# A change to a kernel

A Trainium2 kernel in raw Bass. Each change is traced through the code before it is run; then its result is given, and at the end why.

## The inputs

From the reference program:

~~~python
kernel_name = 'mk_perceiver_d1_seqx_r2_4f2c6f'
~~~

The reference program's inputs, by name, type and shape:

~~~text
x: float32 [8, 128, 512]
ctx_768: float32 [8, 2048, 384]
mask_BxS2_bk0: bool [8, 2048]
L0_xattn_W_q: float32 [512, 512]
L0_xattn_W_k: float32 [384, 512]
L0_xattn_W_v: float32 [384, 512]
L0_xattn_W_o: float32 [512, 512]
L0_xattn_b_o: float32 [512]
L0_attn_Wq: float32 [512, 1024]
L0_attn_Wkv: float32 [512, 2048]
L0_attn_Wo: float32 [1024, 512]
L0_ffn_w_gate: float32 [2048, 512]
L0_ffn_w_up: float32 [2048, 512]
L0_ffn_w_down: float32 [512, 2048]
~~~

## The kernel

This version passes the check below. Parts that the changes do not touch are left out, as marked.

~~~python
from contextlib import ExitStack
import concourse.bass as bass
from concourse import mybir
ALU = mybir.AluOpType
ACT = mybir.ActivationFunctionType
F32 = mybir.dt.float32
F32R = mybir.dt.float32r
BF16 = mybir.dt.bfloat16
I32 = mybir.dt.int32
U8 = mybir.dt.uint8
AX_X = mybir.AxisListType.X
P = 128
# ... lines 13 to 17 left out
START = 3
def kernel_body(nc, x, ctx_768, mask, xa_wq, xa_wk, xa_wv, xa_wo, xa_bo,
                                at_wq, at_wkv, at_wo, w_gate, w_up, w_down, out):
    B, N, D = x.shape
    S, CD = ctx_768.shape[1:]
    DK, CK = D // P, CD // P
    H, DH = xa_wq.shape[1] // 64, 64
    HD2 = at_wq.shape[1]
    PAIRS = HD2 // P
    OK = HD2 // P
# ... lines 28 to 32 left out
    G = N // 16
    PIECE = 1024
    SCALE = 1.0 / 8.0
    assert (N, D, B, H, DH, G, PAIRS) == (P, 512, 8, 8, 64, 8, 8)
    x_mid_dram = nc.dram_tensor("x_mid_dram", [B, N, D], F32, kind="Internal").ap()
    code_dram = nc.dram_tensor("code_dram", [1, B], I32, kind="Internal").ap()
    tern_dram = nc.dram_tensor("tern_dram", [G, P, 3 * PIECE], BF16, kind="Internal").ap()
    with ExitStack() as ctx:
        def sb(name, shape, dt=F32):
            return ctx.enter_context(nc.sbuf_tensor(name, shape, dt))
        ident = sb("ident", [P, P])
        ident_b = sb("ident_b", [P, P], BF16)
# ... lines 45 to 88 left out
        def at(name, kib, *dims, dt=F32):
            return nc.alloc_sbuf_tensor_at(name, [P, *dims], dt, offset=BASE + 1024 * kib)
        class Split:
            def __init__(self, name, kib, *dims):
                size = 4
                for d in dims:
                    size *= d
                self.hi = at(name + "_hi", kib, *dims, dt=F32R)
                self.lo = at(name + "_lo", kib + size // 1024, *dims, dt=F32R)
        x_all = at("x_all", 0, B, D)
# ... lines 99 to 103 left out
        kT = Split("kT", 100, DK, CHUNK)
        qT = Split("qT", 116, DK, P)
        onT = Split("onT", 120, DK, P)
        cx = at("cx", 124, CT, CD)
        v_sb = at("v_sb", 130, CT, D)
        probs = at("probs", 138, H, CHUNK)
        pT = at("pT", 154, 2, CHUNK)
        xo = at("xo", 158, D)
        xn_c = at("xn_c", 160, D)
        on_c = at("on_c", 162, D)
        o_all = at("o_all", 164, B, D)
        qT_all = at("qT_all", 180, DK, B * P)
        bo = at("bo", 196, D)
        wq = Split("wq", 164, DK, D)
        xnT_a = Split("xnT_a", 100, 2, D)
        xn_a = at("xn_a", 88, 2, D)
        q_a = at("q_a", 92, 2, D)
        wq_raw = at("wq_raw", 138, DK, D)
        wk_raw = at("wk_raw", 146, CK, D)
        wv_raw = at("wv_raw", 130, CK, D)
        wo_raw = at("wo_raw", 108, DK, D)
        mask_all = at("mask_all", 158, S, dt=U8)
        wv2_raw = at("wv2_raw", 180, DK, HD2)
        wv2 = Split("wv2", 88, DK, HD2)
        lnT_g = Split("lnT_g", 48, 2, D)
        absw = [at("absw0", 56, 3, PIECE), at("absw1", 68, 3, PIECE)]
        v_all = at("v_all", 124, G, HD2)
        wo2 = Split("wo2", 48, OK, D)
        wo2_raw = at("wo2_raw", 0, D)
        tern = at("tern", 2, 3 * PIECE, dt=BF16)
        o_T = at("o_T", 88, PAIRS, G * P)
# ... lines 135 to 138 left out
        p2 = [[p2_even[:, 0, :], p2_even[:, 1, :]], [p2_odd0[:], p2_odd1[:]]]
        pT2 = at("pT2", 168, 2, 512)
        wqk_raw = at("wqk_raw", 8, 2 * DK, P)
        wqk_even = Split("wqk_even", 80, 2 * DK, P)
        wqk_odd_hi = at("wqk_odd_hi", 12, 2 * DK, P, dt=F32R)
        wqk_odd_lo = at("wqk_odd_lo", 120, 2 * DK, P, dt=F32R)
        wqk_hi_of = [wqk_even.hi, wqk_odd_hi]
        wqk_lo_of = [wqk_even.lo, wqk_odd_lo]
# ... lines 147 to 160 stand in the diff
        bank_b = [b[:, :].bitcast(BF16) for b in bank]
        key_bank = [bank[0], bank[1], bank[2], bank[0]]
        value_bank = [bank[2], bank[0], bank[1], bank[2]]
        started = {}
        def sems(engine, names):
            made = [ctx.enter_context(nc.semaphore(n)) for n in names.split()]
            if engine:
# ... lines 168 to 176 stand in the diff
            "pe", "xnT_ps q_ps qT_ps cxT_ps kT_ps s_ps v_ps pT_ps pv_ps onT_ps lnT_ps xo_ps v2_ps mean_ps qk_ps "
            "s2_ps pT2_ps o2_ps y2_ps wT_ps xqT_ps g_ps u_ps hqT_ps y_ps")
        (wq_hi, wk_hi, wo_hi, xnT_hi, q_done, qT_hi, cxT_hi, kT_hi, v_done, p_done, alpha_done, pT_act, onT_hi, lnT_hi, xo_done,
         wv2_hi, lnTg_done, v2_act, wqk_hi, qT2_done, p2_done, pT2_act, tern_rounded, wo2_hi, oT_hi, wT_act,
         xq_done, xqT_done, sg_done, h_round, hq_done, hqT_done, y_scaled) = sems(
            "act", "wq_hi wk_hi wo_hi xnT_hi q_done qT_hi cxT_hi kT_hi v_done p_done alpha_done pT_act onT_hi lnT_hi xo_done "
            "wv2_hi lnTg_done v2_act wqk_hi qT2_done p2_done pT2_act tern_rounded wo2_hi oT_hi wT_act "
            "xq_done xqT_done sg_done h_round hq_done hqT_done y_scaled")
        (code_made, code_packed, flag_step, ln_step, var_a, xn_a_done, wq_lo, xnT_lo, qTall_done, unseen_done,
         qT_lo, bias_done, cxT_lo, kT_lo, cmax_done, negm_done, shift_done, update_step, l_done, pT_dve, o_done,
         rinv_done, on_done, onT_lo, lnT_lo, ln_step_c, var_c, xn_c_done, wv2_lo, absw_done, v2_dve, asum_done, mean_step,
         wscale_done, wqk_lo, kT2_done, amax2_done, nmax2_done, pT2_dve, rsum2_done, o2_done, tern_clipped, tern_done,
         wo2_lo, oT_lo, x2_done, wT_dve, ln_step_f, var_f, xr_done, h_done, habs_step, hscale_done, h_clip) = sems(
# ... lines 190 to 192 left out
            "wscale_done wqk_lo kT2_done amax2_done nmax2_done pT2_dve rsum2_done o2_done tern_clipped tern_done "
            "wo2_lo oT_lo x2_done wT_dve ln_step_f var_f xr_done h_done habs_step hscale_done h_clip")
        (rstd_a, wv_hi, w_lo, zeroed, biased, x_mid, rstd_c, pn_done, rstd_f, scales_done, down_scaled, y_done) = sems(
            "pool", "rstd_a wv_hi w_lo zeroed biased x_mid rstd_c pn_done rstd_f scales_done down_scaled y_done")
# ... lines 197 to 215 left out
        UNITS = 2 * PAIRS
        def of_groups(t, j, half):
            return t[:, j, 4 * half:4 * half + 4]
# ... lines 219 to 231 left out
        def tile_of(t, n):
            return t[:, bass.ds(within(n), 1), :].rearrange("p a d -> p (a d)")
# ... lines 234 to 239 left out
        def _(sp):
# ... lines 241 to 253 left out
            turned, read = sp.alloc_register("sp_turned"), sp.alloc_register("sp_read")
            sp.reg_mov(turned, START)
            sp.reg_mov(read, START)
            def load_chunk(first_key):
# ... lines 258 to 265 left out
                sp.dma_start(mask_row[:], mask_v[:, bass.ds(first_key, CHUNK)]).then_inc(mrow_in, 16)
# ... lines 267 to 275 left out
            sp.dma_start(wv2_raw[:], wkv_v[:, :, HD2:2 * HD2]).then_inc(wv2_in, 16)
            with sp.Fori(0, B) as b:
                sp.wait_ge(x_mid, START + b + 1)
                sp.dma_start(x_mid_dram[bass.ds(b, 1)].rearrange("a p d -> p (a d)"), tile_of(x_all, b)).then_inc(x_mid_out, 16)
            sp.wait_ge(lnT_lo, START + B)
            sp.wait_ge(x_mid_out, 16 * B)
            for g in range(G):
                if g >= 2:
                    sp.wait_ge(absw_done, START + g - 1)
                to = absw[g % 2]
                sp.dma_start(to[:, 0, :].rearrange("p (t i) -> p t i", t=2), gate_v[g]).then_inc(absw_in[g % 2], 16)
                sp.dma_start(to[:, 1, :].rearrange("p (t i) -> p t i", t=2), up_v[g]).then_inc(absw_in[g % 2], 16)
                sp.dma_start(to[:, 2, :].rearrange("p (t i) -> p t i", t=DK), down_v[g]).then_inc(absw_in[g % 2], 16)
                if g == 0:
                    sp.dma_start(wqk_raw[:, 0:DK, :], wq2_v[:, :, 0:P]).then_inc(wqk_in, 16)
                    sp.dma_start(wqk_raw[:, DK:2 * DK, :], wkv_v[:, :, 0:P]).then_inc(wqk_in, 16)
            def load_weights(piece, slot):
                to, piece = tern_raw[:, bass.ds(slot, 1), :].rearrange("p a n -> p (a n)"), bass.ds(piece, 1)
                for w, (view, t) in enumerate(((gate_v, 2), (up_v, 2), (down_v, DK))):
                    sp.dma_start(to[:, w * PIECE:(w + 1) * PIECE].rearrange("p (t i) -> p t i", t=t),
                                 view[piece].rearrange("a p t i -> p (a t) i")).then_inc(traw_in, 16)
            def pair_weights(column):
                sp.dma_start(wqk_raw[:, 0:DK, :], wq2_v[:, :, bass.ds(column, P)]).then_inc(wqk_in, 16)
                sp.dma_start(wqk_raw[:, DK:2 * DK, :], wkv_v[:, :, bass.ds(column, P)]).then_inc(wqk_in, 16)
            sp.wait_ge(wv2_lo, START + DK)
            load_weights(0, 0)
            sp.dma_start(wo2_raw[:], at_wo[0:P, :]).then_inc(wo2_in, 16)
            sp.wait_ge(traw_in, 48)
# ... lines 304 to 306 left out
            with sp.Fori(1, PAIRS - 1) as m:
                row, column, made = sp.snap(m * P), sp.snap(m * P + P), sp.snap(m - 1)
                ahead, slot, pieces_in = sp.snap(m + 1), sp.snap((m + 1) & 1), sp.snap(48 * (m + 1))
                sp.wait_ge(wqk_lo, START + m + 1)
                pair_weights(column)
                sp.wait_ge(wo2_lo, START + m)
                sp.dma_start(wo2_raw[:], at_wo[bass.ds(row, P), :]).then_inc(wo2_in, 16)
                sp.wait_ge(traw_in, pieces_in)
                sp.wait_ge(tern_done, START + m)
                sp.dma_start(tern_dram[bass.ds(made, 1)].rearrange("a p n -> p (a n)"), tern[:]).then_inc(tern_out, 16)
                load_weights(ahead, slot)
            sp.wait_ge(wo2_lo, START + PAIRS - 1)
# ... lines 319 to 342 stand in the diff
                sp.wait_ge(y_done, START + g + 1)
                sp.dma_start(out[:, bass.ds(first, 16), :],
                             x_all[:, bass.ds(tile, 1), :].rearrange("p a d -> p (a d)")).then_inc(y_out, 16)
            sp.wait_ge(y_out, 16 * G)
        @block.gpsimd
        def _(pool):
            start(pool, "pool")
            nc.gpsimd.memset(ident[:], 0.0).then_inc(const_step, 1)
            nc.gpsimd.memset(ident_b[:], 0.0).then_inc(const_step, 1)
            nc.gpsimd.memset(onehot[:], 0.0).then_inc(const_step, 1)
            nc.gpsimd.memset(block_mask[:], 0.0).then_inc(const_step, 1)
            nc.gpsimd.memset(ones[:], 1.0).then_inc(consts, 1)
            nc.gpsimd.memset(ones_b[:], 1.0).then_inc(consts, 1)
            nc.gpsimd.memset(neg_half[:], -0.5).then_inc(const_step, 1)
            for c in range(NC):
                nc.gpsimd.memset(weight4[:, c:c + 1], float(1 << c)).then_inc(consts, 1)
            for b in range(B):
                nc.gpsimd.memset(weight16[:, b:b + 1], float(2 ** (NC * (b % 4)))).then_inc(const_step, 1)
            pool.wait_ge(const_step, 5 + B)
            nc.gpsimd.memset(block_mask[0:16, :], -BIG).then_inc(const_step, 1)
            for m in (ident, ident_b):
                nc.gpsimd.affine_select(out=m[:], in_=m[:], compare_op=ALU.not_equal, fill=1.0, base=0,
                                        pattern=[[-1, P]], channel_multiplier=1).then_inc(consts, 1)
            v = onehot[0:16, :].rearrange("k (a q) -> k a q", q=16)
            nc.gpsimd.affine_select(out=v, in_=v, compare_op=ALU.not_equal, fill=1.0, base=0,
                                    pattern=[[0, P // 16], [-1, 16]], channel_multiplier=1).then_inc(consts, 1)
            pool.wait_ge(const_step, 6 + B)
            v = block_mask[0:16, :].rearrange("k (a q) -> k a q", q=16)
            nc.gpsimd.affine_select(out=v, in_=v, compare_op=ALU.not_equal, fill=0.0, base=0,
                                    pattern=[[0, CHUNK // 16], [-1, 16]], channel_multiplier=1).then_inc(consts, 1)
            def rsqrt(b, var, done):
                pool.wait_ge(var, START + b + 1)
                nc.gpsimd.tensor_tensor(rstd[:, bass.ds(within(b), 1)], var_eps[:, bass.ds(within(b), 1)], neg_half[:, 0:1], ALU.pow).then_inc(done, 1)
            def residual(b):
                pool.wait_ge(xo_done, START + b + 1)
                nc.gpsimd.tensor_tensor(settled_p[:], ones[:, 0:1], ones[:, 0:1], ALU.mult)
                nc.gpsimd.tensor_tensor(tile_of(x_all, b), tile_of(x_all, b), xo[:], ALU.add).then_inc(x_mid, 1)
# ... lines 380 to 382 left out
            def weights_low(raw, to):
                nc.gpsimd.tensor_tensor(to.lo[:], raw[:], f32(to.hi[:]), ALU.subtract).then_inc(w_lo, 1)
# ... lines 385 to 399 left out
            for b in range(B):
                nc.gpsimd.tensor_tensor(x_all[:, b, :], x_all[:, b, :], bo[:], ALU.add).then_inc(biased, 1)
# ... lines 402 to 448 left out
        def _(pe):
            start(pe, "pe")
            mm, tr = nc.tensor.matmul, nc.tensor.transpose
            def product(to, left, right, nk, waits=None):
                n = 0
                for a, b in (("hi", "hi"), ("lo", "hi"), ("hi", "lo")):
                    for k in range(nk):
                        if waits:
                            waits(a, b, k)
                        last = mm(to, left(k, a), right(k, b), start=(n == 0), stop=(n == 3 * nk - 1))
                        n += 1
                return last
            def part(split, which):
                return split.hi if which == "hi" else split.lo
            pe.wait_ge(consts, 10)
            def turn_x1(t, u):
                pe.wait_ge(xn_a_done, START + 2 * t + u + 1)
                pe.wait_ge(xnT_lo, START + 2 * t + u - 1)
                for k in range(DK):
                    last = tr(bank[u][:, k * P:(k + 1) * P], xn_a[:, u, k * P:(k + 1) * P], ident[:])
# ... lines 469 to 482 left out
            def turn_queries(t, u):
                pe.wait_ge(q_done, START + 2 * t + u + 1)
                pe.wait_ge(qTall_done, START + 2 * t + u - 1)
                for k in range(DK):
                    last = tr(bank[4 + u][:, k * P:(k + 1) * P], q_a[:, u, k * P:(k + 1) * P], ident[:])
# ... lines 488 to 506 left out
            def turn_context(n):
                pe.wait_ge(cx_in, 16 * n + 16)
                for i in range(CK):
                    pe.wait_ge(v_done, START + CT * n - CK + i + 1)
                    for t in range(CT):
                        last = tr(bank[i][:, t * P:(t + 1) * P], cx[:, t, i * P:(i + 1) * P], ident[:])
# ... lines 513 to 530 left out
            def chunk(b, n):
                ahead = pe.snap(n + 1)
                def scores(h):
# ... lines 534 to 541 left out
                    to = bank[3 + h % 2][:]
                    mm(to, ones_b[:], bias_row[:], start=True, stop=False)
                    for a, c in (("hi", "hi"), ("hi", "lo"), ("lo", "hi")):
                        last = mm(to, part(qT, a)[o:o + DH, h // 2, :], part(kT, c)[o:o + DH, h // 2, :],
                                  start=False, stop=(a == "lo"))
                    last.then_inc(s_ps, 1)
                def turn(h):
# ... lines 549 to 554 left out
                    for t in range(CT):
                        last = tr(bank[5 + h % 2][:, t * P:(t + 1) * P], probs[:, h, t * P:(t + 1) * P], ident[:])
                    last.then_inc(pT_ps, 1)
                def attend(h):
# ... lines 559 to 563 left out
                    for t in range(CT):
                        last = mm(bank[7][:, h * DH:(h + 1) * DH], pT[:, h % 2, t * P:(t + 1) * P],
# ... lines 566 to 590 left out
            def turn_output(b):
                pe.wait_ge(on_done, START + b + 1)
                for k in range(DK):
                    last = tr(bank[5][:, k * P:(k + 1) * P], on_c[:, k * P:(k + 1) * P], ident[:])
                last.then_inc(onT_ps, 1)
            def turn_norm(b):
                pe.wait_ge(xn_c_done, START + b + 1)
                pe.wait_ge(lnT_lo, START + b)
                for k in range(DK):
                    last = tr(bank[6][:, k * P:(k + 1) * P], xn_c[:, k * P:(k + 1) * P], ident[:])
                last.then_inc(lnT_ps, 1)
            def project_output(b):
                pe.wait_ge(xo_done, START + b)
                n = 0
                for a, c in (("hi", "hi"), ("hi", "lo"), ("lo", "hi")):
                    pe.wait_ge(onT_lo if a == "lo" else onT_hi, START + b + 1)
                    for k in range(DK):
                        last = mm(bank[7][:], part(onT, a)[:, k, :], part(wo, c)[:, k, :], start=(n == 0), stop=(n == 3 * DK - 1))
# ... lines 609 to 631 left out
            with pe.Fori(0, G // 2) as t:
                for u in range(2):
# ... lines 634 to 636 left out
                    for half in range(2):
                        product(bank[2 * u + half][:], lambda k, w: part(lnT_g, w)[:, u, k * P:(k + 1) * P],
                                lambda k, w: part(wv2, w)[:, k, half * 512:half * 512 + 512], DK).then_inc(v2_ps, 1)
# ... lines 640 to 643 left out
            def project(u, which):
                m, half = u // 2, u % 2
# ... lines 646 to 649 left out
                product(bank[which][:], lambda k, w: (wqk_hi_of if w == "hi" else wqk_lo_of)[m % 2][:, which * DK + k, :],
                        lambda k, w: part(ln_T, w)[:, k, half * 512:half * 512 + 512], DK).then_inc(qk_ps, 1)
            def scores2(u):
                half = u % 2
# ... lines 654 to 659 left out
                for g in range(4):
                    for j in range(2):
                        o = DH * j
                        last = mm(bank[2 + j][:, g * P:(g + 1) * P], qT2[o:o + DH, half, g * P:(g + 1) * P],
                                  kT2[o:o + DH, half, g * P:(g + 1) * P], start=False, stop=(g == 3))
                        if g == 3:
                            last.then_inc(s2_ps, 1)
            def turn2(u):
                for j in range(2):
                    pe.wait_ge(pn_done, START + 2 * u + j + 1)
                    if u:
                        pe.wait_ge(pT2_dve if j else pT2_act, START + u)
                    for g in range(4):
                        last = tr(bank[4 + j][:, g * P:(g + 1) * P], p2[u % 2][j][:, g * P:(g + 1) * P], ident[:])
                    last.then_inc(pT2_ps, 1)
            def attend2(u):
                m, half = u // 2, u % 2
                pe.wait_ge(pT2_act, START + u + 1)
                pe.wait_ge(pT2_dve, START + u + 1)
                if u >= 2:
                    pe.wait_ge(o2_done, START + u - 1)
                for g in range(4):
                    for j in range(2):
                        o = DH * j
                        last = mm(bank[6 + half][o:o + DH, g * P:(g + 1) * P], v_all[:, 4 * half + g, m * P + o:m * P + o + DH],
                                  pT2[:, j, g * P:(g + 1) * P], start=True, stop=True)
                last.then_inc(o2_ps, 1)
            for u in range(UNITS):
                project(u, 0)
                project(u, 1)
                if u >= 2:
                    attend2(u - 2)
# ... lines 692 to 722 stand in the diff
                for k in range(DK):
                    last = tr(bank_b[0][:, k * P:(k + 1) * P], xq[:, u, k * P:(k + 1) * P], ident_b[:])
                last.then_inc(xqT_ps, 1)
            def turn_h(n):
                pe.wait_ge(hqT_done, START + 2 * n)
                for half in range(2):
                    pe.wait_ge(hq_done, START + 2 * n + half + 1)
                    for k in range(8):
                        last = tr(bank_b[1 + half][:, k * P:(k + 1) * P],
                                  hq[:, (8 * half + k) * P:(8 * half + k + 1) * P], ident_b[:])
                    last.then_inc(hqT_ps, 1)
            def up_gate(n, u, columns):
                pe.wait_ge(xqT_done, START + n + 1)
                for c in columns:
                    for which, s, used in ((0, g_ps, sg_done), (1, u_ps, h_done)):
                        pe.wait_ge(used, START + FC * n + c - 1)
                        for k in range(DK):
                            last = mm(bank[3 + 2 * which + c % 2][:], xqT[:, u, k * P:(k + 1) * P],
                                      w_T[:, which, k, c * 512:c * 512 + 512], start=(k == 0), stop=(k == DK - 1))
                        last.then_inc(s, 1)
            def down(n):
                pe.wait_ge(hqT_done, START + 2 * n + 2)
                pe.wait_ge(y_scaled, START + n)
                for k in range(FK):
# ... lines 747 to 752 stand in the diff
            up_gate(1, 1, range(FC))
            turn_x(2, 0)
            with pe.Fori(1, G // 2) as t:
                for u in range(2):
                    m = 2 * t + u
                    up_gate(m, u, range(FC // 2))
# ... lines 759 to 770 left out
        def _(act):
            start(act, "act")
            cp, fn = nc.scalar.copy, nc.scalar.activation
            act.wait_ge(wq_in, 16)
            cp(wq.hi[:], wq_raw[:]).then_inc(wq_hi, 1)
            def x_high(t, u):
                act.wait_ge(xnT_ps, START + 2 * t + u + 1)
                act.wait_ge(q_ps, START + 2 * t + u - 1)
                cp(xnT_a.hi[:, u, :], bank[u][:]).then_inc(xnT_hi, 1)
            def q_copy(t, u):
                act.wait_ge(q_ps, START + 2 * t + u + 1)
                act.wait_ge(qT_ps, START + 2 * t + u - 1)
                cp(q_a[:, u, :], bank[2 + u][:]).then_inc(q_done, 1)
# ... lines 784 to 786 left out
            cp(wk.hi[:], wk_raw[:]).then_inc(wk_hi, 1)
            with act.Fori(1, B // 2) as t:
# ... lines 789 to 792 left out
            cp(wo.hi[:], wo_raw[:]).then_inc(wo_hi, 1)
# ... lines 794 to 800 left out
            def context_high(n):
                for i in range(CK):
                    act.wait_ge(cxT_ps, START + CK * n + i + 1)
                    cp(cxT.hi[:, i, :], bank[i][:]).then_inc(cxT_hi, 1)
            def key_high(n, g):
                act.wait_ge(kT_ps, START + DK * n + g + 1)
                cp(kT.hi[:, g, :], key_bank[g][:]).then_inc(kT_hi, 1)
            def value_copy(n, t):
                act.wait_ge(v_ps, START + CT * n + t + 1)
                cp(v_sb[:, t, :], value_bank[t][:]).then_inc(v_done, 1)
# ... lines 811 to 850 left out
            def norm_high(b):
                act.wait_ge(lnT_ps, START + b + 1)
                to = ln_T.hi[:].rearrange("p k (g i q) -> p k g i q", i=B, q=16)[:, :, :, bass.ds(within(b), 1), :]
# ... lines 854 to 891 left out
            def group_copy(g, u):
# ... lines 893 to 895 left out
                cp(lnT_g.lo[:, u, :].rearrange("p (k q) -> p k q", q=P), f32(ln_T.lo[:, :, tokens])).then_inc(lnTg_done, 1)
            def weights_high(m):
                act.wait_ge(wqk_in, 32 * m + 32)
                if m >= 2:
                    act.wait_ge(qk_ps, START + 4 * m - 4)
                cp(wqk_hi_of[m % 2][:], wqk_raw[:]).then_inc(wqk_hi, 1)
# ... lines 902 to 904 left out
            with act.Fori(0, G // 2) as t:
                for u in range(2):
                    g = 2 * t + u
                    act.wait_ge(v2_ps, START + 2 * g + 1)
                    cp(v_all[:, bass.ds(g, 1), 0:512].rearrange("p a n -> p (a n)"), bank[2 * u][:]).then_inc(v2_act, 1)
                    group_copy(g + 2, u)
            def query_copy(u):
                act.wait_ge(qk_ps, START + 2 * u + 1)
                if u >= 2:
                    act.wait_ge(s2_ps, START + 2 * u - 2)
                cp(qT2[:, u % 2, :], bank[0][:]).then_inc(qT2_done, 1)
            def exp2(u, j):
                act.wait_ge(nmax2_done, START + 2 * u + j + 1)
                if u >= 2:
                    act.wait_ge(pT2_ps, START + 2 * u - 3 + j)
                for g in range(4):
                    a = 4 * (u % 2) + g
                    last = fn(p2[u % 2][j][:, g * P:(g + 1) * P], bank[2 + j][:, g * P:(g + 1) * P], ACT.Exp,
                              bias=nmax2[:, j, g:g + 1], scale=SCALE, accum_out=sum2[:, j, a:a + 1])
                last.then_inc(p2_done, 1)
            def prob_copy(u):
                act.wait_ge(pT2_ps, START + 2 * u + 1)
                if u:
                    act.wait_ge(o2_ps, START + u)
                cp(pT2[:, 0, :], bank[4][:]).then_inc(pT2_act, 1)
            def ternary_round(m, w):
                act.wait_ge(tern_clipped, START + 3 * m + w + 1)
                piece = raw_piece(m, w)
                made = fn(piece, piece, ACT.Copy, bias=ROUND, scale=wscale[:, w:w + 1])
                if w == 2:
                    made.then_inc(tern_rounded, 1)
            def output_weights_high(m):
                act.wait_ge(wo2_in, 16 * m + 16)
                if m:
                    act.wait_ge(wo2_lo, START + m)
                cp(wo2.hi[:, m, :], wo2_raw[:]).then_inc(wo2_hi, 1)
            act.wait_ge(v2_act, START + G)
            for u in range(UNITS):
                m, half = u // 2, u % 2
# ... lines 944 to 949 left out
                    exp2(u - 1, 1)
                if half == 0:
                    ternary_round(m, 0)
                    ternary_round(m, 1)
                else:
                    ternary_round(m, 2)
# ... lines 956 to 982 stand in the diff
                fn(xq[:, u, :], xn_f[:, u, :], ACT.Copy, bias=-ROUND).then_inc(xq_done, 1)
            def x_copy(n, u):
                act.wait_ge(xqT_ps, START + n + 1)
                cp(xqT[:, u, :], bank_b[0][:, 0:D]).then_inc(xqT_done, 1)
            def silu(n, u, c):
                act.wait_ge(g_ps, START + FC * n + c + 1)
# ... lines 989 to 992 left out
            def rounded_h(n, u, half):
                act.wait_ge(hscale_done, START + n + 1)
                h = h_f[:, u, half * F // 2:(half + 1) * F // 2]
                fn(h, h, ACT.Copy, bias=ROUND, scale=qs[:, u, 7:8]).then_inc(h_round, 1)
            def quantised_h(n, u, half):
                act.wait_ge(h_clip, START + 2 * n + half + 1)
                act.wait_ge(hqT_ps, START + 2 * n)
                of = slice(half * F // 2, (half + 1) * F // 2)
                fn(hq[:, of], h_f[:, u, of], ACT.Copy, bias=-ROUND).then_inc(hq_done, 1)
            def h_copy(n, half):
                act.wait_ge(y_ps, START + n)
                act.wait_ge(hqT_ps, START + 2 * n + half + 1)
                cp(hqT[:, half * 1024:half * 1024 + 1024], bank_b[1 + half]).then_inc(hqT_done, 1)
# ... lines 1006 to 1010 left out
            def mlp_tile(n, u, last_y=None, next_x=None):
# ... lines 1012 to 1017 left out
                if not (isinstance(n, int) and n < 2):
                    h_copy(n - 2, 0)
                silu(n, u, 2)
                if not (isinstance(n, int) and n < 2):
                    h_copy(n - 2, 1)
                silu(n, u, 3)
                if not (isinstance(n, int) and n < 1):
# ... lines 1025 to 1034 stand in the diff
            quantised_h(0, 0, 0)
            quantised_h(0, 0, 1)
            with act.Fori(1, G // 2) as t:
                def around_first():
                    with act.If(t > 1):
                        scaled_y(2 * t - 3, 1)
                    quantised_x(2 * t + 1, 1)
                def around_second():
                    scaled_y(2 * t - 2, 0)
                    with act.If(t < G // 2 - 1):
                        quantised_x(2 * t + 2, 0)
                def next_first():
                    x_copy(2 * t + 1, 1)
                def next_second():
                    with act.If(t < G // 2 - 1):
                        x_copy(2 * t + 2, 0)
# ... lines 1051 to 1061 left out
            for half in range(2):
                quantised_h(G - 1, 1, half)
# ... lines 1064 to 1068 left out
        def _(dve):
            start(dve, "dve")
            ts, tt, red, tc = nc.vector.tensor_scalar, nc.vector.tensor_tensor, nc.vector.tensor_reduce, nc.vector.tensor_copy
# ... lines 1072 to 1077 left out
            def low(to, of, hi):
                return tt(to, of, f32(hi), ALU.subtract)
# ... lines 1080 to 1089 left out
            def x_low(t, u):
                dve.wait_ge(xnT_hi, START + 2 * t + u + 1)
                low(xnT_a.lo[:, u, :], bank[u][:], xnT_a.hi[:, u, :]).then_inc(xnT_lo, 1)
# ... lines 1093 to 1281 left out
            with dve.Fori(0, G // 2) as t:
                for u in range(2):
# ... lines 1284 to 1288 left out
                    tc(v_all[:, bass.ds(g, 1), 512:1024].rearrange("p a n -> p (a n)"), bank[2 * u + 1][:]).then_inc(v2_dve, 1)
            def weights_low(m):
                dve.wait_ge(wqk_hi, START + m + 1)
                low(wqk_lo_of[m % 2][:], wqk_raw[:], wqk_hi_of[m % 2][:]).then_inc(wqk_lo, 1)
# ... lines 1293 to 1295 left out
            red(asum3[:], asum[:].rearrange("p g w -> p w g"), AX_X, ALU.add).then_inc(asum_done, 1)
# ... lines 1297 to 1301 left out
            def key_copy2(u):
                dve.wait_ge(qk_ps, START + 2 * u + 2)
# ... lines 1304 to 1306 left out
            def top2(u, j):
                dve.wait_ge(s2_ps, START + 2 * u + j + 1)
                red(amax2[:, j, :], bank[2 + j][:].rearrange("p (g q) -> p g q", q=P), AX_X, ALU.max).then_inc(amax2_done, 1)
                dve.wait_ge(amax2_done, START + 2 * u + j + 1)
                ts(nmax2[:, j, :], amax2[:, j, :], -SCALE, None, ALU.mult).then_inc(nmax2_done, 1)
            def total2(u, j):
                dve.wait_ge(p2_done, START + 2 * u + j + 1)
                nc.vector.reciprocal(of_groups(rsum2, j, u % 2), of_groups(sum2, j, u % 2)).then_inc(rsum2_done, 1)
            def prob_copy2(u):
                dve.wait_ge(pT2_ps, START + 2 * u + 2)
                if u:
                    dve.wait_ge(o2_ps, START + u)
                tc(pT2[:, 1, :], bank[5][:]).then_inc(pT2_dve, 1)
            def output2(u):
                m, half = u // 2, u % 2
                dve.wait_ge(o2_ps, START + u + 1)
                tc(o_T[:, m, half * 512:half * 512 + 512], bank[6 + half][:]).then_inc(o2_done, 1)
            def ternary_clip(m, w):
                dve.wait_ge(traw_in, 48 * m + 48)
                ts(raw_piece(m, w), raw_piece(m, w), wmean[:, w:w + 1], nmean[:, w:w + 1], ALU.min, ALU.max).then_inc(tern_clipped, 1)
            def ternary_finish(m):
                dve.wait_ge(tern_rounded, START + m + 1)
                if m:
                    dve.wait_ge(tern_out, 16 * m)
                ts(tern[:], tern_raw[:, m % 2, :], -ROUND, None, ALU.add).then_inc(tern_done, 1)
            def output_weights_low(m):
                dve.wait_ge(wo2_hi, START + m + 1)
                low(wo2.lo[:, m, :], wo2_raw[:], wo2.hi[:, m, :]).then_inc(wo2_lo, 1)
            dve.wait_ge(v2_dve, START + G)
            for u in range(UNITS):
                m, half = u // 2, u % 2
                if u:
                    top2(u - 1, 0)
                    top2(u - 1, 1)
                if u >= 2:
                    prob_copy2(u - 2)
                if half == 0:
                    for w in range(3):
                        ternary_clip(m, w)
                if u:
                    total2(u - 1, 0)
                key_copy2(u)
                if u:
# ... lines 1350 to 1368 stand in the diff
                settle()
                own(dve, ln_step_f, 7 * n, nc.vector.bn_aggr(mv[:, u, :], stats[:, u, :]), 2)
                ts(var_eps[:, bass.ds(within(n), 1)], mv[:, u, 1:2], EPS, None, ALU.add).then_inc(var_f, 1)
            def ln_b(n, u):
                one = lambda ins, i: own(dve, ln_step_f, 7 * n, ins, i)
                dve.wait_ge(rstd_f, START + n + 1)
                dve.wait_ge(xq_done, START + n - 1)
                one(ts(xn_f[:, u, :], tile_of(x_all, n), mv[:, u, 0:1], rstd[:, bass.ds(within(n), 1)], ALU.subtract, ALU.mult), 3)
                red(qs[:, u, 0:1], xn_f[:, u, :], AX_X, ALU.max, apply_absolute_value=True).then_inc(ln_step_f, 1)
            def ln_c(n, u):
                one = lambda ins, i: own(dve, ln_step_f, 7 * n, ins, i)
                dve.wait_ge(ln_step_f, START + 7 * n + 4)
                one(ts(qs[:, u, 1:2], qs[:, u, 0:1], CLIP, 1.0 / 127.0, ALU.max, ALU.mult), 5)
# ... lines 1382 to 1409 stand in the diff
                dve.wait_ge(u_ps, START + FC * n + c + 1)
                if c == 0:
                    dve.wait_ge(scales_done, START + 2 * n + 2)
                    dve.wait_ge(hq_done, START + 2 * n - 2)
                stt(h_f[:, u, c * 512:c * 512 + 512], bank[5 + c % 2][:], qs[:, u, 4:5], sg[:, c % 2, :],
                    ALU.mult, ALU.mult).then_inc(h_done, 1)
# ... lines 1416 to 1425 left out
            def clip_h(n, u, half):
                dve.wait_ge(h_round, START + 2 * n + half + 1)
                h = h_f[:, u, half * F // 2:(half + 1) * F // 2]
                ts(h, h, ROUND - 128.0, ROUND + 127.0, ALU.max, ALU.min).then_inc(h_clip, 1)
            def mlp_tile(n, u, first, ahead):
                hidden(n, u, 0)
                ahead(ln_a)
# ... lines 1433 to 1435 left out
                ahead(ln_b)
# ... lines 1437 to 1441 left out
                ahead(ln_c)
            mlp_tile(0, 0, True, lambda step: step(2, 0))
            mlp_tile(1, 1, False, lambda step: step(3, 1))
            with dve.Fori(1, G // 2) as t:
# ... lines 1446 to 1473 left out
~~~

## The check

Each version is built for the chip and then run in the instruction-level simulator with its race detector on. The run must end, and the outputs must be finite and agree with the reference within bounds. A version can fail by a data race, a semaphore race, a deadlock, NaN or inf, wrong values, a read of memory that it has not written, or a refusal by the build. The simulator fills memory that was never written with NaN and refuses most reads of bytes that still belong to an earlier tile.

## Change 1, to the kernel above

~~~diff
--- before.py
+++ after.py
@@ -147,14 +147,15 @@
         tern_raw = at("tern_raw", 172, 2, 3 * PIECE)
         w_T = at("w_T", 16, 2, DK, F, dt=BF16)
         wd_T = at("wd_T", 124, FK, D, dt=BF16)
-        tstage = at("tstage", 140, 2, 3 * PIECE, dt=BF16)
-        oT = Split("oT", 160, 2, HD2)
+        tstage = at("tstage", 172, 2, 3 * PIECE, dt=BF16)
+        oT_hi_of = [at("oT0_hi", 80, HD2, dt=F32R), at("oT1_hi", 156, HD2, dt=F32R)]
+        oT_lo_of = [at("oT0_lo", 84, HD2, dt=F32R), at("oT1_lo", 160, HD2, dt=F32R)]
         h_f = at("h_f", 48, 2, F)
         hq = at("hq", 64, F, dt=BF16)
         hqT = at("hqT", 68, F, dt=BF16)
-        xn_f = at("xn_f", 180, 2, D)
-        xq = at("xq", 76, 2, D, dt=BF16)
-        xqT = at("xqT", 78, 2, D, dt=BF16)
+        xn_f = at("xn_f", 192, 2, D)
+        xq = at("xq", 120, 2, D, dt=BF16)
+        xqT = at("xqT", 122, 2, D, dt=BF16)
         sg = at("sg", 80, 2, 512)
         y_s = at("y_s", 84, D)
         bank = [ctx.enter_context(nc.psum_tensor(f"bank{i}", [P, 512], F32)) for i in range(8)]
@@ -168,9 +169,9 @@
                 started.setdefault(engine, []).extend(made)
             return made
         (x_in0, x_in1, x_in, wq_in, wk_in, wv_in, wo_in, bo_in, mask_in, code_out, code_in, cx_in, mrow_in, x_mid_out, wv2_in,
-         absw_in0, absw_in1, xg_in, wqk_in, wo2_in, traw_in, tern_out, tst_in0, tst_in1, y_out, consts, const_step) = sems(
+         absw_in0, absw_in1, xg_in0, xg_in1, wqk_in, wo2_in, traw_in, tern_out, tst_in0, tst_in1, y_out, consts, const_step) = sems(
             None, "x_in0 x_in1 x_in wq_in wk_in wv_in wo_in bo_in mask_in code_out code_in cx_in mrow_in x_mid_out wv2_in "
-            "absw_in0 absw_in1 xg_in wqk_in wo2_in traw_in tern_out tst_in0 tst_in1 y_out consts const_step")
+            "absw_in0 absw_in1 xg_in0 xg_in1 wqk_in wo2_in traw_in tern_out tst_in0 tst_in1 y_out consts const_step")
         absw_in, tst_in = [absw_in0, absw_in1], [tst_in0, tst_in1]
         (xnT_ps, q_ps, qT_ps, cxT_ps, kT_ps, s_ps, v_ps, pT_ps, pv_ps, onT_ps, lnT_ps, xo_ps, v2_ps, mean_ps, qk_ps,
          s2_ps, pT2_ps, o2_ps, y2_ps, wT_ps, xqT_ps, g_ps, u_ps, hqT_ps, y_ps) = sems(
@@ -319,24 +320,26 @@
             sp.dma_start(wo2_raw[:], at_wo[(PAIRS - 1) * P:PAIRS * P, :]).then_inc(wo2_in, 16)
             sp.wait_ge(tern_done, START + PAIRS - 1)
             sp.dma_start(tern_dram[PAIRS - 2], tern[:]).then_inc(tern_out, 16)
+            def load_ternary(n):
+                sp.dma_start(tstage[:, n % 2, :], tern_dram[n]).then_inc(tst_in[n % 2], 16)
+            def gather(g, landed):
+                sp.dma_start(x_all[:, g, :], x_mid_dram[:, 16 * g:16 * g + 16, :]).then_inc(landed, 16)
+            sp.wait_ge(tern_out, 16 * (PAIRS - 2))
+            load_ternary(0)
+            load_ternary(1)
+            sp.wait_ge(qk_ps, START + 2 * UNITS)
+            for g in range(4, G):
+                gather(g, xg_in1)
+            sp.wait_ge(wo2_lo, START + PAIRS)
+            gather(0, xg_in0)
             sp.wait_ge(tern_done, START + PAIRS)
             sp.dma_start(tern_dram[PAIRS - 1], tern[:]).then_inc(tern_out, 16)
-            sp.wait_ge(o2_ps, START + UNITS)
             sp.wait_ge(tern_out, 16 * PAIRS)
-            def load_ternary(piece, u, turned):
-                sp.wait_ge(wT_ps, turned)
-                sp.dma_start(tstage[:, u, :], tern_dram[bass.ds(piece, 1)].rearrange("a p n -> p (a n)")).then_inc(tst_in[u], 16)
-            for u in range(2):
-                load_ternary(u, u, START)
-            sp.wait_ge(wo2_lo, START + PAIRS)
-            for b in range(B):
-                sp.dma_start(x_all[16 * b:16 * b + 16, :, :],
-                             x_mid_dram[b].rearrange("(g q) d -> q g d", q=16)).then_inc(xg_in, 16)
-            with sp.Fori(1, G // 2) as t:
-                pieces = [sp.snap(2 * t + u) for u in range(2)]
-                turned = sp.snap(START + 6 * t)
-                for u in range(2):
-                    load_ternary(pieces[u], u, turned)
+            for g in range(1, 4):
+                gather(g, xg_in0)
+            for n in range(2, G):
+                sp.wait_ge(wT_ps, START + 3 * (n - 1))
+                load_ternary(n)
             with sp.Fori(0, G) as g:
                 first = sp.snap(16 * g)
                 tile = sp.snap(g)
@@ -692,31 +695,49 @@
                 scores2(u)
                 if u:
                     turn2(u - 1)
-            turn2(UNITS - 1)
+            def turn2_last(j):
+                u = UNITS - 1
+                pe.wait_ge(pn_done, START + 2 * u + j + 1)
+                pe.wait_ge(pT2_dve if j else pT2_act, START + u)
+                for g in range(4):
+                    last = tr(bank[4 + j][:, g * P:(g + 1) * P], p2[u % 2][j][:, g * P:(g + 1) * P], ident[:])
+                last.then_inc(pT2_ps, 1)
+            def turn_weights(n, w):
+                if w == 0:
+                    pe.wait_ge(tst_in[n % 2], 16 * (n // 2) + 16)
+                if n:
+                    pe.wait_ge(wT_dve if w == 1 else wT_act, START + (n if w == 1 else 2 * n))
+                to = bank_b[(0, 1, 4)[w] if n == 0 else (5, 1, 6)[w]]
+                for j in range(8):
+                    if w < 2:
+                        i = (j % 4) * 2 + j // 4
+                    else:
+                        i = (j % 2) * 4 + j // 2
+                    last = tr(to[:, i * P:(i + 1) * P], tstage[:, n % 2, w * PIECE + j * P:w * PIECE + (j + 1) * P], ident_b[:])
+                last.then_inc(wT_ps, 1)
+            def project_out(n):
+                pe.wait_ge(oT_lo, START + n + 1)
+                if n >= 2:
+                    pe.wait_ge(x2_done, START + n - 1)
+                product(bank[2 + n % 2][:], lambda k, w: (oT_hi_of if w == "hi" else oT_lo_of)[n % 2][:, k * P:(k + 1) * P],
+                        lambda k, w: part(wo2, w)[:, k, :], OK).then_inc(y2_ps, 1)
+            turn_weights(0, 0)
+            turn_weights(0, 1)
             attend2(UNITS - 2)
+            turn2_last(0)
+            pe.wait_ge(wo2_lo, START + PAIRS)
+            project_out(0)
+            turn2_last(1)
+            project_out(1)
             attend2(UNITS - 1)
-            pe.wait_ge(wo2_lo, START + PAIRS)
-            pe.wait_ge(o2_done, START + UNITS)
-            with pe.Fori(0, G // 2) as t:
-                for u in range(2):
-                    n = 2 * t + u
-                    pe.wait_ge(tst_in[u], 16 * t + 16)
-                    for w in range(3):
-                        pe.wait_ge(wT_dve if w == 1 else wT_act, START + (n if w == 1 else 2 * n))
-                        for j in range(8):
-                            if w < 2:
-                                i = (j % 4) * 2 + j // 4
-                            else:
-                                i = (j % 2) * 4 + j // 2
-                            last = tr(bank_b[4 + w][:, i * P:(i + 1) * P],
-                                      tstage[:, u, w * PIECE + j * P:w * PIECE + (j + 1) * P], ident_b[:])
-                        last.then_inc(wT_ps, 1)
-                    pe.wait_ge(oT_lo, START + n + 1)
-                    pe.wait_ge(x2_done, START + 2 * t)
-                    product(bank[2 + u][:], lambda k, w: part(oT, w)[:, u, k * P:(k + 1) * P],
-                            lambda k, w: part(wo2, w)[:, k, :], OK).then_inc(y2_ps, 1)
-            pe.wait_ge(wT_act, START + 2 * G)
-            pe.wait_ge(wT_dve, START + G)
+            turn_weights(0, 2)
+            for n in range(1, G - 1):
+                for w in range(3):
+                    turn_weights(n, w)
+                if n < G - 2:
+                    project_out(n + 1)
+            for w in range(3):
+                turn_weights(G - 1, w)
             def turn_x(n, u):
                 pe.wait_ge(xq_done, START + n + 1)
                 pe.wait_ge(xqT_done, START + n)
@@ -747,6 +768,9 @@
                     last = mm(bank[7][:], hqT[:, k * P:(k + 1) * P], wd_T[:, k, :], start=(k == 0), stop=(k == FK - 1))
                 last.then_inc(y_ps, 1)
             turn_x(0, 0)
+            project_out(G - 1)
+            pe.wait_ge(wT_act, START + 2 * G)
+            pe.wait_ge(wT_dve, START + G)
             pe.wait_ge(x2_done, START + G)
             up_gate(0, 0, range(FC))
             turn_x(1, 1)
@@ -956,27 +980,31 @@
                     if m < PAIRS - 1:
                         weights_high(m + 1)
                     output_weights_high(m)
+            def out_high(n):
+                act.wait_ge(o2_done, START + (UNITS if n >= 4 else UNITS - 1))
+                if n >= 2:
+                    act.wait_ge(y2_ps, START + n - 1)
+                cp(oT_hi_of[n % 2][:].rearrange("p (k q) -> p k q", q=P), o_T[:, :, n * P:(n + 1) * P]).then_inc(oT_hi, 1)
+            def gate_copy(n):
+                act.wait_ge(wT_ps, START + 3 * n + 1)
+                cp(w_T[:, 0, :, n * 256:(n + 1) * 256], bank_b[0 if n == 0 else 5].rearrange("p (k c) -> p k c", k=DK)).then_inc(wT_act, 1)
+            def down_copy(n):
+                act.wait_ge(wT_ps, START + 3 * n + 3)
+                cp(wd_T[:, 2 * n:2 * n + 2, :].rearrange("p j c -> p (j c)"), bank_b[4 if n == 0 else 6]).then_inc(wT_act, 1)
             prob_copy(UNITS - 2)
             exp2(UNITS - 1, 0)
+            out_high(0)
             exp2(UNITS - 1, 1)
+            out_high(1)
+            gate_copy(0)
             prob_copy(UNITS - 1)
-            act.wait_ge(o2_done, START + UNITS)
-            def out_high(n, u):
-                act.wait_ge(y2_ps, START + n - 1)
-                cp(oT.hi[:, u, :].rearrange("p (k q) -> p k q", q=P), o_T[:, :, bass.ds(n * P, P)]).then_inc(oT_hi, 1)
-            def weights_copy(n):
-                act.wait_ge(wT_ps, START + 3 * n + 1)
-                cp(w_T[:, 0, :, bass.ds(n * 256, 256)], bank_b[4].rearrange("p (k c) -> p k c", k=DK)).then_inc(wT_act, 1)
-                act.wait_ge(wT_ps, START + 3 * n + 3)
-                cp(wd_T[:, bass.ds(2 * n, 2), :].rearrange("p j c -> p (j c)"), bank_b[6]).then_inc(wT_act, 1)
-            for u in range(2):
-                out_high(u, u)
-            with act.Fori(0, G // 2 - 1) as t:
-                for u in range(2):
-                    weights_copy(2 * t + u)
-                    out_high(2 * t + u + 2, u)
-            for u in range(2):
-                weights_copy(G - 2 + u)
+            out_high(2)
+            down_copy(0)
+            for n in range(1, G - 1):
+                if n < G - 2:
+                    out_high(n + 2)
+                gate_copy(n)
+                down_copy(n)
             def quantised_x(n, u):
                 act.wait_ge(xr_done, START + n + 1)
                 act.wait_ge(xqT_ps, START + n - 1)
@@ -1025,10 +1053,12 @@
                     rounded_h(n - 1, 1 - u, 1)
                 if next_x:
                     next_x()
+            quantised_x(0, 0)
+            gate_copy(G - 1)
+            down_copy(G - 1)
+            x_copy(0, 0)
             act.wait_ge(y2_ps, START + G)
-            quantised_x(0, 0)
             quantised_x(1, 1)
-            x_copy(0, 0)
             mlp_tile(0, 0)
             x_copy(1, 1)
             mlp_tile(1, 1, lambda: quantised_x(2, 0), lambda: x_copy(2, 0))
@@ -1350,19 +1380,10 @@
                     total2(u - 1, 1)
                 if u >= 2:
                     output2(u - 2)
-                if half == 1:
+                if half == 1 and m < PAIRS - 1:
                     ternary_finish(m)
-                    if m < PAIRS - 1:
-                        weights_low(m + 1)
+                    weights_low(m + 1)
                     output_weights_low(m)
-            top2(UNITS - 1, 0)
-            top2(UNITS - 1, 1)
-            prob_copy2(UNITS - 2)
-            total2(UNITS - 1, 0)
-            total2(UNITS - 1, 1)
-            output2(UNITS - 2)
-            prob_copy2(UNITS - 1)
-            output2(UNITS - 1)
             def ln_a(n, u):
                 settle()
                 own(dve, ln_step_f, 7 * n, nc.vector.bn_stats(stats[:, u, :], tile_of(x_all, n)), 1)
@@ -1382,28 +1403,48 @@
                 one(nc.vector.reciprocal(qs[:, u, 2:3], qs[:, u, 1:2]), 6)
                 one(ts(xn_f[:, u, :], xn_f[:, u, :], qs[:, u, 2:3], 127.0, ALU.mult, ALU.min), 7)
                 ts(xn_f[:, u, :], xn_f[:, u, :], -128.0, ROUND, ALU.max, ALU.add).then_inc(xr_done, 1)
-            def project_tile(t, u, meanwhile=None):
-                n = 2 * t + u
+            def out_low(n):
+                dve.wait_ge(oT_hi, START + n + 1)
+                low(oT_lo_of[n % 2][:].rearrange("p (k q) -> p k q", q=P), o_T[:, :, n * P:(n + 1) * P],
+                    oT_hi_of[n % 2][:].rearrange("p (k q) -> p k q", q=P)).then_inc(oT_lo, 1)
+            def up_copy(n):
                 dve.wait_ge(wT_ps, START + 3 * n + 2)
-                tc(w_T[:, 1, :, bass.ds(n * 256, 256)], bank_b[5].rearrange("p (k c) -> p k c", k=DK)).then_inc(wT_dve, 1)
-                if meanwhile:
-                    meanwhile()
-                dve.wait_ge(xg_in, 16 * B)
+                tc(w_T[:, 1, :, n * 256:(n + 1) * 256], bank_b[1].rearrange("p (k c) -> p k c", k=DK)).then_inc(wT_dve, 1)
+            def x2(n):
+                dve.wait_ge(xg_in0 if n < 4 else xg_in1, 16 * 4)
                 dve.wait_ge(y2_ps, START + n + 1)
-                tt(tile_of(x_all, n), tile_of(x_all, n), bank[2 + u][:], ALU.add).then_inc(x2_done, 1)
-            def out_low(n, u):
-                dve.wait_ge(oT_hi, START + n + 1)
-                low(oT.lo[:, u, :].rearrange("p (k q) -> p k q", q=P), o_T[:, :, bass.ds(n * P, P)],
-                    oT.hi[:, u, :].rearrange("p (k q) -> p k q", q=P)).then_inc(oT_lo, 1)
-            for u in range(2):
-                out_low(u, u)
-            with dve.Fori(0, G // 2 - 1) as t:
-                for u in range(2):
-                    project_tile(t, u)
-                    out_low(2 * t + u + 2, u)
-            dve.wait_ge(x2_done, START + G - 2)
-            project_tile(G // 2 - 1, 0, lambda: (ln_a(0, 0), ln_b(0, 0), ln_c(0, 0)))
-            project_tile(G // 2 - 1, 1, lambda: (ln_a(1, 1), ln_b(1, 1), ln_c(1, 1)))
+                tt(x_all[:, n, :], x_all[:, n, :], bank[2 + n % 2][:], ALU.add).then_inc(x2_done, 1)
+            top2(UNITS - 1, 0)
+            prob_copy2(UNITS - 2)
+            top2(UNITS - 1, 1)
+            output_weights_low(PAIRS - 1)
+            total2(UNITS - 1, 0)
+            output2(UNITS - 2)
+            out_low(0)
+            total2(UNITS - 1, 1)
+            out_low(1)
+            ternary_finish(PAIRS - 1)
+            up_copy(0)
+            prob_copy2(UNITS - 1)
+            x2(0)
+            out_low(2)
+            output2(UNITS - 1)
+            for n in range(1, G - 1):
+                x2(n)
+                if n < G - 2:
+                    out_low(n + 2)
+                up_copy(n)
+                if n == G - 3:
+                    dve.wait_ge(x2_done, START + 1)
+                    ln_a(0, 0)
+                    ln_b(0, 0)
+                    ln_c(0, 0)
+            up_copy(G - 1)
+            dve.wait_ge(x2_done, START + 2)
+            ln_a(1, 1)
+            ln_b(1, 1)
+            ln_c(1, 1)
+            x2(G - 1)
             dve.wait_ge(x2_done, START + G)
             def hidden(n, u, c):
                 dve.wait_ge(sg_done, START + FC * n + c + 1)
~~~

### Trace

Step 1. The diff in order.
- Map (KiB above BASE): tstage moves to 172–184; oT splits into oT0 at 80–88 and oT1 at 156–164; xn_f goes to 192–196, xq to 120–122, xqT to 122–124.
- Semaphores: xg_in becomes xg_in0 and xg_in1, in both the tuple and the name string.
- SP: two early ternary loads, x_all gathered per tile, loops unrolled.
- PE: unit 15's turn2 is split; weight turns use banks 0, 1, 4 for n=0 and 5, 1, 6 after; project_out uses banks 2 and 3; project_out(7) moves behind turn_x(0, 0).
- ACT: out_high, gate_copy, down_copy reordered; quantised_x(0, 0) and x_copy(0, 0) come earlier.
- DVE: the tail of unit 15 is interleaved with out_low, up_copy and x2; ln of tiles 0 and 1 comes earlier.

Step 2. tstage lies exactly on tern_raw slot 0 (each slot is 12 KiB). Can the loads overwrite piece 6? SP first passes `sp.wait_ge(tern_done, START + PAIRS - 1)`, so ternary_finish(6) has read slot 0, after ACT's rounding. Piece 7 uses slot 1, 184–196. The loads read tern_dram[0] and [1].

Step 3. Is `sp.wait_ge(tern_out, 16 * (PAIRS - 2))` met by a mixture, since seven stores are issued before it? ternary_finish(6) itself waits for `16 * m` = 96 before it raises tern_done, and store 6 is issued only after that. Thus 96 was reached by stores 0 to 5 alone, and the wait is already satisfied by an ordered count.

Step 4. Gathers. Tiles 4–5 cover wqk_raw (8–12), tiles 6–7 wqk_odd_hi (12–16); qk_ps at START+32 means that all 32 products are complete. The waits inside project are left out, but those products consume both halves of the weights. Tile 0 covers wo2_raw, freed by wo2_lo at START+8, which follows wo2_hi. Tiles 1–3 cover tern (2–8), released by tern_out at 128. The source [8,16,512] has 65,536 elements, as has the destination [128,512]; partition 16b+q matches the final store's order. The same 3-D against 2-D form appears in the output store. Each xg semaphore gets four DMAs, and x2 waits for the full 64.

Step 5. Later loads: n=2 waits for wT_ps START+3, when turns (0,0..2) are done; n=3 for START+6; n=7 for START+18. Slot n%2 is free each time. tst_in targets run 16, 32, 48, 64 per slot, one DMA in flight on each.

Step 6. PE after the loop. Turns (0,0) and (0,1) write banks 0 and 1 with no wait on a copy. Do query_copy(15) and key_copy2(15) still read them? scores2(15), already issued, multiplies qT2 and kT2 made by those copies; its wait lines are left out, yet the printed tail does not alter them. Turn (0,2) uses bank 4 after attend2(15), which waits for pT2_act START+16, so prob_copy(15) has finished.

Step 7. project_out(0) writes bank 2, scores of unit 15, j=0. turn2_last(0) waited for pn_done START+31, which follows exp2(15,0). project_out(1) writes bank 3 after turn2_last(1), pn_done START+32. Both are closed. top2's reads precede the exps through nmax2_done.

Step 8. Is o_T complete for out_high(0)? It waits for o2_done START+15, units 0 to 14. Unit 14 is pair 7, half 0; columns 0–511 of all eight pairs are then written. Groups 4–7 ask for START+16. oT0 on wqk_even: its last reader is project(13), and o2_done 15 follows attend2(14), issued later on PE; the Trainium skill's tensor engine page says that matmuls complete in program order. oT1 at 156–164 meets buffers declared in left-out lines 135–138. If these are qT2, kT2 or p2_even, exp2(15,1) or attend2(14) already lies behind their last reads; the placement of p2_odd is not shown.

Step 9. Does the unit-15 tail deadlock?
- DVE: total2(15,0) needs exp2(15,0), which ACT runs second. output2(14) needs attend2(14), which needs only tst_in and prob copies of 14. out_low(0) needs out_high(0). total2(15,1) needs exp2(15,1), after out_high(0), whose o2_done has come. out_low(1) follows.
- ternary_finish(7) needs tern_out 112; store 6 was issued earlier. up_copy(0) needs wT_ps START+2, turn (0,1).
- prob_copy2(15) needs pT2_ps START+32. x2(0) needs tiles 0–3, which need tern_done START+8, already raised by the earlier ternary_finish(7).
- attend2(15) needs prob_copy(15) and prob_copy2(15), neither of which waits for it. out_high(2) needs y2_ps START+1.
The chain advances.

Step 10. Loop n=1. PE: turn (1,0) into bank 5 needs wT_act START+2 (gate and down of 0); prob_copy2(15)'s read of bank 5 is behind attend2(15). Turn (1,1) needs wT_dve START+1. Turn (1,2) into bank 6: output2(14) precedes oT_lo START+1, already waited for. project_out(2) needs oT_lo START+3 and x2_done START+1. ACT: out_high(3) needs y2_ps START+2. DVE: x2(1), out_low(3), up_copy(1) at wT_ps START+5.

Step 11. Middle n=3: out_high(5) waits for y2_ps START+4, project_out(3), issued at PE's n=2; it overwrites oT1, last read there. project_out(4) waits for x2_done START+3, so bank 2 is free from x2(2). up_copy(3) waits for START+11, turn (3,1), which needs wT_dve START+3.

Step 12. End. DVE n=5 does x2(5), out_low(7), up_copy(5), then ln of tile 0; n=6 x2(6), whose y2_ps START+7 comes from PE's n=5. ACT quantised_x(0,0) depends on DVE and pool, not on turn (7,*), so gate_copy(7) follows. PE turn (7,0) needs wT_act START+14, then turn_x(0,0) needs xq_done START+1, then project_out(7) needs x2_done START+6. ACT reaches y2_ps START+8 only after x_copy(0,0), which PE has supplied. No cycle.

Step 13. New overlays. xn_f covers the end of tern_raw slot 1; DVE's own ternary_finish(7) is issued before x2(0), and `dve.wait_ge(x2_done, START + 1)` stands before ln of tile 0; ACT's rounding precedes ternary_finish(7). xq and xqT cover wqk_odd_lo, read last by project(15). wd_T covers v_all: down_copy(0) waits for turn (0,2), behind attend2(15). w_T is written only after project(15). sg and y_s cover oT0, but silu follows `act.wait_ge(y2_ps, START + G)`. h_f and hq cover wo2, used after x2_done START+G.

Step 14. MLP banks. Bank 0 for turn_x: gate_copy(0) is behind wT_act. Banks 3–6: up_gate follows wT_act START+16 and x2_done START+8. Banks 1 and 2: wT_dve START+8 and x2(6) close them. Bank 7: output2(15) is behind out_high(4) and oT_lo START+5.

Step 15. Early ln: tile 0 waits for x2_done START+1, tile 1 for START+2; ln_step_f increments keep the order n=0, then n=1. ln_b(1) waits for xq_done START+0. Pool's var_f handling is left out and indexed by n alone.

Step 16. No printed access is left unordered and no wait is unreachable. The riskiest new access is the load into tstage over tern_raw slot 0, closed by `sp.wait_ge(tern_done, START + PAIRS - 1)`. The residual doubt is oT1 at 156–164 against unprinted buffers. The forecast is a pass.

Verdict before the run: it passes the check (chance of passing: 83 in 100).

### Result

The version passed the check. It also gave the right result on a Trainium2 chip.

## Why change 1 passed

A near version failed with a data race:

~~~text
RaceCondition: Single-core race (core 0)
READ(tern_raw_110) without proper synchronization with prior op WRITE(oT1_lo_117) which is DVE instruction #649, but this READ is only synchronized with DVE instructions through #646.
Prior Instruction I-5562 : DVE TensorTensor wait:S[oT_hi]>=5 out=[dt.float32r@oT1_lo_117_set:[[1024, 128], [1, 1024]]] in=[dt.float32@o_T_99_set+128:[[8192, 128], [1024, 8], [1, 128]], dt.float32@oT1_hi_115_set:[[1024, 128], [1, 1024]]] op=AluOpType.subtract  update:S[oT_lo]++1
[cut]
~~~

From that version to this one:

~~~diff
--- before.py
+++ after.py
@@ -149,6 +149,6 @@
         wd_T = at("wd_T", 124, FK, D, dt=BF16)
         tstage = at("tstage", 172, 2, 3 * PIECE, dt=BF16)
-        oT_hi_of = [at("oT0_hi", 80, HD2, dt=F32R), at("oT1_hi", 184, HD2, dt=F32R)]
-        oT_lo_of = [at("oT0_lo", 84, HD2, dt=F32R), at("oT1_lo", 188, HD2, dt=F32R)]
+        oT_hi_of = [at("oT0_hi", 80, HD2, dt=F32R), at("oT1_hi", 156, HD2, dt=F32R)]
+        oT_lo_of = [at("oT0_lo", 84, HD2, dt=F32R), at("oT1_lo", 160, HD2, dt=F32R)]
         h_f = at("h_f", 48, 2, F)
         hq = at("hq", 64, F, dt=BF16)
~~~

The near version broke at oT1, the second out-projection buffer. DVE runs `out_low(1)` and then `ternary_finish(PAIRS - 1)`, which reads `tern_raw[:, m % 2, :]` for m = 7, that is slot 1. tern_raw starts at 172 and holds two slots of 12 KiB, so slot 1 is 184–196.

Here `at("oT1_hi", 156, ...)` and `at("oT1_lo", 160, ...)` put oT1 at 156–164, clear of tern_raw. The near version used 184 and 188, inside slot 1.

Its message names the write: `oT_hi]>=5` is START + n + 1 with n = 1, so it is `out_low(1)`. The reader of tern_raw is not named; it is likely `ternary_finish(7)`. ACT's rounding of piece 7 stands earlier on ACT than `out_high(1)`, so it is no candidate. `ternary_finish` waits on tern_rounded and tern_out, and on no oT_lo.

The rule comes from the message: a read needs synchronisation with a prior write, even on DVE. The vector engine page of the Trainium skill agrees that DRAIN does not make a same-engine read-after-write safe. A wait on oT_lo alone would still leave piece 7 overwritten (not run).

The trace in hindsight. The forecast was right, but no step compared oT1 with tern_raw, the overlap in the near version. Step 8 came closest, and step 16 kept only a doubt about unprinted buffers.

Step 9 is false where it says attend2(14) "needs only tst_in and prob copies of 14": `attend2` also waits for o2_done at START + u - 1, START+13 here. `output2(12)` in the main loop meets that, so the conclusion stands. Step 1 is false where it says that ln of tile 1 comes earlier: on DVE it still runs between the up copy of piece 7 and the x2 add of tile 7, as before. Only its x2_done wait is looser, and only tile 0's ln moved forward.

Step 8 guessed at the buffers of the left-out lines at 156–164; step 6 rested on left-out scores2 waits, step 7 on left-out pool code behind pn_done, step 15 on left-out pool code. The pass settles these for the checker; the chip run gave a right result.

To carry over. When a change moves a scratch buffer and interleaves its writes with the last use of an older buffer, compare the byte ranges, and check for every overlap that the older buffer's last read comes before the new write, even on one engine.
